# A change to a kernel

A Trainium2 kernel in raw Bass. Each change is traced through the code before it is run; then its result is given, and at the end why.

## The inputs

The reference program's inputs, by name, type and shape:

~~~text
L0_attn_x: float32 [2, 2048, 256]
L0_attn_qkv_w: float32 [768, 256]
L0_attn_qkv_b: float32 [768]
L0_attn_out_w: float32 [256, 256]
L0_attn_out_b: float32 [256]
L0_ffn_router_w0: float32 [256, 32]
L0_ffn_wg0: float32 [32, 256, 128]
L0_ffn_wu0: float32 [32, 256, 128]
L0_ffn_wd0: float32 [32, 128, 256]
L0_ffn_router_w1: float32 [256, 32]
L0_ffn_wg1: float32 [32, 256, 128]
L0_ffn_wu1: float32 [32, 256, 128]
L0_ffn_wd1: float32 [32, 128, 256]
L1_attn_Wq: float32 [256, 256]
L1_attn_Wk: float32 [256, 256]
L1_attn_Wv: float32 [256, 256]
L1_attn_Wb: float32 [256, 16]
L1_attn_Wg: float32 [256, 16]
L1_attn_Wo: float32 [256, 256]
L1_attn_bo: float32 [256]
L1_attn_ln1_g: float32 [256]
L1_attn_ln1_b: float32 [256]
L1_attn_ln2_g: float32 [256]
L1_attn_ln2_b: float32 [256]
L1_attn_w1: float32 [256, 1024]
L1_attn_b1: float32 [1024]
L1_attn_w2: float32 [1024, 256]
L1_attn_b2: float32 [256]
L1_ffn_norm_g: float32 [256]
L1_ffn_norm_b: float32 [256]
L1_ffn_slot_g: float32 [256]
L1_ffn_slot_b: float32 [256]
L1_ffn_scale: float32 [1]
L1_ffn_slot_embeds: float32 [16, 64, 256]
L1_ffn_Wg: float32 [16, 256, 512]
L1_ffn_bg: float32 [16, 512]
L1_ffn_Wu: float32 [16, 256, 512]
L1_ffn_bu: float32 [16, 512]
L1_ffn_Wd: float32 [16, 512, 256]
L1_ffn_bd: float32 [16, 256]
~~~

## The kernel

This version passes the check below. Parts that the changes do not touch are left out, as marked.

~~~python
from contextlib import ExitStack
import numpy as np
import concourse.bass as bass
from concourse import mybir
F32 = mybir.dt.float32
BF16 = mybir.dt.bfloat16
I32 = mybir.dt.int32
U32 = mybir.dt.uint32
ALU = mybir.AluOpType
ACT = mybir.ActivationFunctionType
X = mybir.AxisListType.X
P = 128
D = 256
KD = D // P
B = 2
# ... lines 16 to 19 left out
H = 16
HD = D // H
EPS = 1e-5
class Steps:
    def __init__(self, sem, per=1, ahead=2):
        self.sem, self.per, self.ahead = sem, per, ahead
    def prime(self, eng):
        eng.sem_inc(self.sem, self.per * self.ahead)
    def at(self, t, j=None):
        return t * self.per + (self.ahead * self.per + (self.per if j is None else j))
    def before(self, t, back=None):
        back = self.ahead if back is None else back
        return t * self.per + (self.ahead - back + 1) * self.per
class Transfers:
    def __init__(self, sems, per=1, soft=False):
        self.sems, self.per, self.primed, self.ring = sems, per, 0 if soft else 32, len(sems)
    def prime(self, eng):
        for s in self.sems:
            eng.sem_inc(s, 32 * self.per)
    def at(self, t, p):
        step = 32 // self.ring
        return t * (step * self.per) + (self.primed + 32 - step * p) * self.per
# ... lines 42 to 45 left out
    def before(self, t, p):
        step = 32 // self.ring
        return t * (step * self.per) + (32 - step * p) * self.per
# ... lines 49 to 65 left out
class Semaphores:
# ... lines 67 to 72 left out
    def take(self, name, soft=False):
        if soft:
            return self.lasting.enter_context(self.nc.semaphore(name))
# ... lines 76 to 80 left out
            def _(sp):
                for sem in self.taken:
                    sp.sem_clear(sem)
        self.ctx.close()
        self.taken = []
class Phase:
    def __init__(self, nc, name, sems):
        self.nc, self.name, self.sems, self.ctx = nc, name, sems, ExitStack()
# ... lines 89 to 93 left out
    def sb(self, name, shape, dt=F32):
        return self.ctx.enter_context(self.nc.sbuf_tensor(f"{self.name}_{name}", shape, dt))
    def ps(self, name, shape, dt=F32):
        return self.ctx.enter_context(self.nc.psum_tensor(f"{self.name}_{name}", shape, dt))
    def sem(self, name, soft=False):
        return self.sems.take(f"{self.name}_{name}", soft)
    def steps(self, name, per=1, ahead=2):
        return Steps(self.sem(name), per, ahead)
    def transfers(self, name, per=1, soft=False, ring=2):
# ... lines 103 to 111 left out
        def _(pool):
            pool.memset(ident[:, :], 0.0).then_inc(zeroed, 1)
            pool.wait_ge(zeroed, 1)
            pool.affine_select(out=ident[:, :], in_=ident[:, :], compare_op=ALU.not_equal, fill=1.0,
                               base=0, pattern=[[-1, P]], channel_multiplier=1).then_inc(made, 1)
            pool.wait_ge(made, 1)
# ... lines 118 to 141 left out
    both = np.stack([lay(cos), lay(sin)], axis=1)
# ... lines 143 to 148 left out
    N = NT // GT
# ... lines 150 to 181 left out
        block = ph.block()
        @block.sync
        def _(sp):
            x_landed.prime(sp)
            sp.dma_start(w_in[:, :, :], qkv_w.rearrange("(c p) d -> p c d", p=P)).then_inc(w_in_landed, 16)
            sp.dma_start(bias[:, :], row_broadcast(qkv_b)).then_inc(consts_in, 16)
            sp.dma_start(rope_sb[:, :, :, :], rope).then_inc(consts_in, 16)
            def load(t, p):
                sp.wait_ge(norm.sem, norm.before(t))
                hold(sp, gate)
                sp.dma_start(x_in[:, p, :, :], x[bass.ds(t * GP, GP), :].rearrange("(n q) c -> q n c", q=P)).then_inc(x_landed.sems[p], 32)
            staged(sp, N, load)
# ... lines 194 to 276 left out
        def _(act):
            w_kept.prime(act)
            xn_t_ready.prime(act)
            for c in range(WC):
                act.wait_ge(w_turned.sem, w_turned.at(c))
                nc.scalar.copy(w_t[:, :, c * P:(c + 1) * P],
                               ps_t[c % 2][:, 0:D].rearrange("q (k n) -> q k n", k=KD)).then_inc(w_kept.sem, 1)
            def keep(t, p):
                act.wait_ge(projected.sem, projected.before(t, 1))
                for k in range(KD):
                    act.wait_ge(turned.sem, turned.at(t, k + 1))
                    nc.scalar.copy(xn_t[:, k, :], ps_t[k][:, :]).then_inc(xn_t_ready.sem, 1)
            staged(act, N, keep)
def phase_attention(nc, sems, qk_sb, v_sb, o_sb, ident, ident_bf, zeros, slots_x, slots_y, zeroed):
# ... lines 291 to 309 left out
    with Phase(nc, "att", sems) as ph:
# ... lines 311 to 319 left out
        sums = ph.sb("sums", [P, NT, H])
# ... lines 321 to 350 left out
        block = ph.block()
# ... lines 352 to 374 left out
        def _(sp):
            zero_slots(nc, sp, zeros, slots_x, slots_y, zeroed)
            sp.wait_ge(zeroed, 16 * ZEROINGS)
        @block.gpsimd
        def _(pool):
# ... lines 380 to 402 left out
            def split_keys(n, h, p):
# ... lines 404 to 417 left out
                pool.tensor_copy(ks[:, :, 1:6:4, :], ks[:, :, 0:1, :].to_broadcast([P, ST, 2, HD])).then_inc(split_k.sem, 1)
                pool.tensor_copy(ks[:, :, 3, :], ks[:, :, 2, :]).then_inc(split_k.sem, 1)
            def copy_v(n, h, p):
# ... lines 421 to 423 left out
                pool.tensor_copy(v_h[:, p, :, 0:HD], v_sb[:, tiles, bass.ds(h * HD, HD)]).then_inc(v_copied.sem, 1)
# ... lines 425 to 440 left out
            def keep_sum(n, h, p, chunk):
# ... lines 442 to 445 left out
                pool.tensor_copy(o_sb[:, tiles, bass.ds(h * HD, HD)], part[:, :, 0:HD]).then_inc(o_out.sem, 1)
                pool.tensor_copy(sums[:, tiles, bass.ds(h, 1)], part[:, :, HD:HD + 1]).then_inc(o_out.sem, 1)
# ... lines 448 to 470 left out
        def _(pe):
# ... lines 472 to 507 left out
            def score(n, p, j, half):
# ... lines 509 to 511 left out
                pe.wait_ge(expd.sem, expd.at(n, j * NH + half - NH + 1))
# ... lines 513 to 576 left out
        def _(act):
# ... lines 578 to 594 left out
            def step(n, h, p, j, left, first):
                c, g = divmod(j, GS)
                if left >= 0:
                    for half in range(NH):
# ... lines 599 to 601 left out
                        nc.scalar.activation(prob[:, i % RING, :, :].rearrange("q a w -> q (a w)"), ps_s[half][:, :],
                                             ACT.Exp, scale=SCALE).then_inc(expd.sem, 1)
# ... lines 604 to 622 left out
        def _(v):
# ... lines 624 to 628 left out
            v.memset(v_h[:, :, :, HD:VW], 0.0).then_inc(set_up, 1)
            v.wait_ge(set_up, 3)
            v.memset(v_h[:, :, :, HD:HD + 1], 1.0).then_inc(set_up, 1)
# ... lines 632 to 671 left out
def phase_route(nc, sems, x, o_sb, out_w, out_b, routers, x1_sb, xn_sb, lg_sb, top_val, top_idx, ident):
    N = NT // GT
    with Phase(nc, "route", sems) as ph:
# ... lines 675 to 713 left out
        block = ph.block()
        @block.sync
        def _(sp):
            x_landed.prime(sp)
            sp.dma_start(w_in[:, :, :], out_w.rearrange("(c p) d -> p c d", p=P)).then_inc(consts_in, 16)
            sp.dma_start(bias[:, 0, :], row_broadcast(out_b)).then_inc(consts_in, 16)
            for g, r in enumerate(routers):
                sp.dma_start(r_w[:, :, g * E:(g + 1) * E], r.rearrange("(k p) e -> p k e", p=P)).then_inc(consts_in, 16)
            def load(t, p):
                sp.wait_ge(x1_ready.sem, x1_ready.before(t))
                hold(sp, gate)
                sp.dma_start(x_in[:, p, :, :], x[bass.ds(t * GP, GP), :].rearrange("(n q) c -> q n c", q=P)).then_inc(x_landed.sems[p], 32)
            staged(sp, N, load)
        @block.gpsimd
        def _(pool):
# ... lines 729 to 733 left out
            def add_bias(t, p):
                pool.wait_ge(x_landed.sems[p], x_landed.at(t, p))
                pool.tensor_tensor(x_in[:, p, :, :], x_in[:, p, :, :], bias[:, :, :].to_broadcast([P, GT, D]), ALU.add).then_inc(x_b_ready.sem, 1)
# ... lines 737 to 842 left out
        both = ph.sb("both", [P, NT, GE], BF16)
        before = ph.sb("before", [P, NT + 1, GE], BF16)
# ... lines 845 to 865 left out
        block = ph.block()
# ... lines 867 to 957 left out
        def _(act):
            act.wait_ge(step, n["shifted"])
            nc.scalar.activation(work[:, :, :, :], work[:, :, :, :], ACT.Exp).then_inc(exped, 1)
            nc.scalar.activation(gap[:, :, :, :], gap[:, :, :, :], ACT.Exp).then_inc(exped, 1)
        @block.tensor
        def _(pe):
            pe.wait_ge(made, 6)
            pe.wait_ge(step, n["before"])
            pe.matmul(ps_n[:, 0:GE], ones[:, :], before[:, NT, :], start=True, stop=True).then_inc(counted, 1)
            NB = 512 // GE
            for i, ps in enumerate(ps_w):
                pe.matmul(ps[:, :], tri[:, :], both[:, i * NB:(i + 1) * NB, :].rearrange("q t e -> q (t e)"),
                          start=True, stop=False)
                mm = pe.matmul(ps[:, :], ones[:, :], before[:, i * NB:(i + 1) * NB, :].rearrange("q t e -> q (t e)"),
                               start=False, stop=True)
            mm.then_inc(counted, 1)
        @block.gpsimd
        def _(pool):
            pool.iota(iota_e[:, :], pattern=[[1, E]], base=0, channel_multiplier=0,
                      allow_small_or_imprecise_dtypes=True).then_inc(made, 1)
            pool.iota(iota_t[:, :], pattern=[[1, TE]], base=0, channel_multiplier=0,
                      allow_small_or_imprecise_dtypes=True).then_inc(made, 1)
            pool.memset(ones[:, :], 1.0).then_inc(made, 1)
            pool.memset(tri[:, :], 1.0).then_inc(made, 1)
            pool.wait_ge(made, 4)
            pool.affine_select(out=tri[:, :], in_=tri[:, :], compare_op=ALU.is_gt, fill=0.0, base=0,
                               pattern=[[1, P]], channel_multiplier=-1).then_inc(made, 1)
            pool.nop().then_inc(made, 1)
# ... lines 986 to 1006 left out
    N = SLOT_TILES
# ... lines 1008 to 1032 left out
        block = ph.block()
# ... lines 1034 to 1058 left out
        def _(pool):
            if g == 0:
                for to in range(G):
                    scatter_tokens(pool, to, xn_sb, pos, slots_x, scattered[to])
                pool.wait_ge(scattered[G - 1], 16 * SCATTERS)
# ... lines 1064 to 1113 left out
        def _(v):
            for s in (h_ready, h_t_ready):
                s.prime(v)
            def multiply(t, p):
                v.wait_ge(silu.sem, silu.at(t))
                v.tensor_tensor(h[:, p % 2, :], gs[:, p % 2, :], ps_g[p % 2][:, HID:2 * HID], ALU.mult).then_inc(h_ready.sem, 1)
            def keep_h(t, p):
                v.wait_ge(h_turned.sem, h_turned.at(t))
                v.tensor_copy(h_t[:, p % 2, :], ps_h[p % 2][:, 0:P]).then_inc(h_t_ready.sem, 1)
            staged(v, N, multiply, keep_h, unroll=2 * GT)
PW = 3 * D + 2 * H
def phase_combine(nc, sems, x1_sb, z_sb, weight, pos, slots_y, w_qkv, w_bg, ln_g, ln_b, proj, ident):
    HALVES = ((0, 512), (512, PW))
    N = NT // GT
    NY = G * TOPK
    with Phase(nc, "comb", sems) as ph:
        w_in = ph.sb("w_in", [P, KD, PW])
        w_s = ph.sb("w_s", [P, KD, PW])
# ... lines 1132 to 1177 left out
        block = ph.block()
# ... lines 1179 to 1232 left out
        def _(v):
# ... lines 1234 to 1236 left out
            for k in range(KD):
                v.tensor_scalar(w_s[:, k, :], w_in[:, k, :], g_col[:, k:k + 1], None, ALU.mult).then_inc(scaled, 1)
                v.tensor_copy(b_wide[:, k, :], b_col[:, k:k + 1].to_broadcast([P, P])).then_inc(scaled, 1)
            v.wait_ge(scaled, 2 * KD)
            v.tensor_scalar(w_s[:, :, 0:D], w_s[:, :, 0:D], float(HD) ** -0.5, None, ALU.mult).then_inc(scaled, 1)
            v.tensor_scalar(w_in[:, :, 0:D], w_in[:, :, 0:D], float(HD) ** -0.5, None, ALU.mult).then_inc(scaled, 1)
# ... lines 1243 to 1338 left out
CL = 16
NC = T // CL
NCB = S // CL
HR = H // 2
LW = HR * CL
CPT = P // CL
def phase_gram(nc, sems, proj, gram, halves, ident):
    HC = P // 32
    with Phase(nc, "gram", sems) as ph:
# ... lines 1348 to 1364 left out
        block = ph.block()
# ... lines 1366 to 1410 left out
        def _(act):
            kept.prime(act)
            act.wait_ge(set_up, 3)
            def keep(t, p):
                act.wait_ge(turned.sem, turned.at(t))
                act.wait_ge(grams.sem, grams.before(t))
                nc.scalar.copy(k_t[:, p, :, :], ps_t[p][:, KD:2 * KD, :]).then_inc(kept.sem, 1)
                for e in range(2):
                    nc.scalar.activation(rhs[:, p, :, :, e, :].rearrange("q x c i -> q x c i"),
                                         ps_t[p][:, :, :].rearrange("q x (c i) -> q x c i", i=32),
                                         ACT.Copy, scale=halves[:, e:e + 1]).then_inc(kept.sem, 1)
            staged(act, NT, keep)
        @block.vector
        def _(v):
# ... lines 1425 to 1428 left out
            for e in range(2):
                v.tensor_reduce(halves[:, e:e + 1], by_block[:, e:CPT:2], X, ALU.add).then_inc(set_up, 1)
            v.wait_ge(set_up, 3)
            def select(t, p):
                v.wait_ge(stored.sems[p], stored.before(t, p))
                for pair in range(2):
                    got = ps_g[pair][:, :, 0:256].rearrange("q r (x i) -> q r x i", i=32)
                    v.wait_ge(grams.sem, grams.at(t, pair + 1))
                    v.tensor_scalar(tmp[:, pair], got[:, :, :, 0:CL], halves[:, 0:1], None, ALU.mult).then_inc(halved.sem, 1)
# ... lines 1438 to 1444 left out
def phase_lanes(nc, sems, proj, gram, t_p, factors):
    ROUNDS = 2 * B
    with Phase(nc, "lanes", sems) as ph:
# ... lines 1448 to 1452 left out
        gam = ph.sb("gam", [P, 2, HR, CL])
# ... lines 1454 to 1470 left out
        block = ph.block()
# ... lines 1472 to 1504 left out
        def _(act):
# ... lines 1506 to 1508 left out
            for r in range(ROUNDS):
# ... lines 1510 to 1512 left out
                for i in range(2):
                    own = slice(4 * i, 4 * i + 4)
# ... lines 1515 to 1519 left out
                for i in range(2):
                    own = slice(4 * i, 4 * i + 4)
                    nc.scalar.copy(by_head(fac[:, b, :, 0, :], p, i),
                                   gam[:, p, own, :].rearrange("q (f e) t -> q f e t", f=2)).then_inc(facs.sem, 1)
                    nc.scalar.copy(by_head(fac[:, b, :, 1, :], p, i),
                                   decay[:, p, :, own, CL - 1].rearrange("q t (f e) -> q f e t", f=2)).then_inc(facs.sem, 1)
        @block.gpsimd
        def _(pool):
# ... lines 1528 to 1534 left out
            for r in range(ROUNDS):
# ... lines 1536 to 1538 left out
                for t in range(1, CL):
                    if t > 1:
                        pool.wait_ge(decays.sem, decays.at(r, t - 1))
                    pool.tensor_tensor(decay[:, p, 0:t, :, t], decay[:, p, 0:t, :, t - 1],
                                       g[:, p, :, t].unsqueeze(1).to_broadcast([P, t, HR]), ALU.mult).then_inc(decays.sem, 1)
# ... lines 1544 to 1578 left out
def phase_mix(nc, sems, proj, t_p, factors, halves, w_q, gam_col, u_o, k_end, ident):
    LOADS = 4
    HALF = H // 2
    with Phase(nc, "mix", sems) as ph:
# ... lines 1583 to 1614 left out
        block = ph.block()
# ... lines 1616 to 1621 left out
        def _(sp):
# ... lines 1623 to 1640 left out
            def store(t, p):
# ... lines 1642 to 1647 left out
                sp.dma_start(k_end[bass.ds(t * P, P), :], k_out[:, p % 2].rearrange("q h d -> q (h d)")).then_inc(stored.sems[p % 2], 32)
# ... lines 1649 to 1652 left out
        def _(pool):
# ... lines 1654 to 1656 left out
            pool.tensor_copy(ends_wide[:, :, :, :], ends[:, :, :].unsqueeze(3).to_broadcast([P, B, H, HD])).then_inc(ends_wid, 1)
# ... lines 1658 to 1680 left out
        def _(pe):
# ... lines 1682 to 1689 left out
            def first(t, p):
# ... lines 1691 to 1694 left out
                for h in range(H):
                    for r in range(4):
                        own = slice(32 * r, 32 * r + 32)
                        mm = pe.matmul(ps_x[p % 2][own, 32 * h:32 * h + 32], wide[own, p % 2, place(h), :, :].rearrange("q a t -> q (a t)"),
                                       k_v[own, p % 2, h, :, :].rearrange("q a d -> q (a d)"), start=True, stop=True, skip_group_check=True)
                mm.then_inc(firsts.sem, 1)
            def second(t, p):
# ... lines 1702 to 1705 left out
                for h in range(H):
                    for r in range(4):
                        own = slice(32 * r, 32 * r + 32)
                        mm = pe.matmul(ps_y[p % 2][own, 32 * h:32 * h + 32], wide[own, p % 2, H + place(h), :, :].rearrange("q a t -> q (a t)"),
                                       nat[own, p, 0:2, h, :], start=True, stop=True, skip_group_check=True)
                mm.then_inc(seconds.sem, 1)
            def turn(t, p):
                pe.wait_ge(y_kept.sem, y_kept.at(t))
                pe.wait_ge(w_q_kept.sem, w_q_kept.before(t))
                for half in range(KD):
                    for i, a in enumerate((0, 3)):
                        c = (half * 2 + i) * P
                        mm = pe.transpose(ps_t[p % 2][:, c:c + P], nat[:, p, a, half * HALF:(half + 1) * HALF, :].rearrange("q h d -> q (h d)"), ident[:, :])
# ... lines 1719 to 1721 left out
        def _(act):
            for s in (wide_t, wide_p, x_kept, w_q_kept):
                s.prime(act)
            def widen(p, places, done):
                for e in range(2):
                    nc.scalar.activation(wide[:, p % 2, places, e, :], tp_in[:, p, places, :], ACT.Copy, scale=halves[:, e:e + 1]).then_inc(done.sem, 1)
            def widen_t(t, p):
                act.wait_ge(landed.sems[p], landed.at(t, p))
                act.wait_ge(firsts.sem, firsts.before(t))
                widen(p, slice(0, H), wide_t)
            def keep_x(t, p):
                act.wait_ge(seconds.sem, seconds.before(t))
                widen(p, slice(H, 2 * H), wide_p)
# ... lines 1735 to 1737 left out
                for a in range(2):
                    nc.scalar.copy(nat[:, p % 2, a, :, :], ps_x[p % 2].rearrange("q (h a d) -> q h a d", a=2, d=HD)[:, :, a, :]).then_inc(x_kept.sem, 1)
            def keep_w_q(t, p):
                act.wait_ge(turned.sem, turned.at(t))
                hold(act, gate)
                for half in range(KD):
                    nc.scalar.copy(w_q[:, half, bass.ds(t * CPT, CPT), :, :],
                                   ps_t[p % 2][:, half * 2 * P:(half + 1) * 2 * P].rearrange("q (a n t) -> q n a t", a=2, t=CL)).then_inc(w_q_kept.sem, 1)
            staged(act, NT, widen_t, idle, keep_x, idle, keep_w_q, unroll=LOADS)
            act.wait_ge(ends_turned, 1)
            nc.scalar.copy(gam_col[:, :, :].rearrange("q a (i n) -> q i a n", i=B),
# ... lines 1749 to 1751 left out
        def _(v):
            y_kept.prime(v)
            def keep_y(t, p):
                got = ps_y[p % 2].rearrange("q (h a d) -> q h a d", a=2, d=HD)
                v.wait_ge(seconds.sem, seconds.at(t))
                v.wait_ge(qk_scaled.sem, qk_scaled.at(t, 1))
                v.wait_ge(stored.sems[p], stored.before(t, p))
                v.wait_ge(turned.sem, turned.before(t))
                v.tensor_tensor(nat[:, p, 3, :, :], got[:, :, 0, :], q_gam[:, p % 2, :, :], ALU.subtract).then_inc(y_kept.sem, 1)
# ... lines 1761 to 1777 stand in the diff
        cleared = ph.sem("cleared")
        landed = ph.transfers("landed", 3 * SETS)
        fetched = ph.steps("fetched", 2 * SETS)
# ... lines 1781 to 1788 stand in the diff
            pass
        @block.sync
# ... lines 1791 to 1797 stand in the diff
                    hold(sp, gate)
                for s in range(SETS):
                    b, half = divmod(s, KD)
                    own = bass.ds(t * CB + b * NCB, CB)
                    cols = slice(half * P, (half + 1) * P)
                    rows = u_o.rearrange("(n t) a x -> n t a x", t=CL)[own]
                    for a in range(2):
                        sp.dma_start(u_in[32 * s + CL * a:32 * s + CL * (a + 1), p, :, :],
                                     rows[:, :, a, cols].rearrange("n t x -> t n x")).then_inc(landed.sems[p], 32)
                    sp.dma_start(k_in[32 * s:32 * s + CL, p, :, :],
                                 k_end.rearrange("(n t) x -> n t x", t=CL)[own][:, :, cols].rearrange("n t x -> t n x")).then_inc(landed.sems[p], 32)
            def store(t, p):
                for b in range(B):
                    sp.wait_ge(us[b].sem, us[b].at(t))
                    hold(sp, gate)
                for s in range(SETS):
                    b, half = divmod(s, KD)
                    sp.dma_start(o_dram.rearrange("(n t) x -> n t x", t=CL)[bass.ds(t * CB + b * NCB, CB)][:, :, half * P:(half + 1) * P].rearrange("n t x -> t n x"),
                                 u[32 * s + CL:32 * s + 2 * CL, p, :, :]).then_inc(stored.sems[p], 32)
            staged(sp, N, load, store)
            for t in (N - 2, N - 1):
                sp.wait_ge(stored.sems[t % 2], stored.at(t, t % 2))
        @block.gpsimd
        def _(pool):
# ... lines 1822 to 1849 stand in the diff
                                own = slice(32 * j, 32 * j + 32)
# ... lines 1851 to 1856 stand in the diff
                        for s in range(KD * b, KD * b + KD):
                            own = slice(32 * s, 32 * s + 32)
# ... lines 1859 to 1886 stand in the diff
                for c in range(CB):
                    for b in range(B):
                        own = slice(64 * b, 64 * b + 64)
                        v.wait_ge(w_s[b].sem, w_s[b].at(t, c + 1))
                        v.tensor_tensor(u[own, p, c, :].rearrange("q (j x) -> q j x", j=4), u_in[own, p, c, :].rearrange("q (j x) -> q j x", j=4),
                                        ps_w[own, :, 0:32], ALU.subtract).then_inc(us[b].sem, 1)
# ... lines 1893 to 1902 stand in the diff
    N = NT // GT
    with Phase(nc, "mlp", sems) as ph:
        wo_sb = ph.sb("wo_sb", [P, KD, D])
        w1_sb = ph.sb("w1_sb", [P, KD, FB, P])
        w2_sb = ph.sb("w2_sb", [P, FB, D])
        g_col = ph.sb("g_col", [P, KD])
        b_col = ph.sb("b_col", [P, KD])
        b1_col = ph.sb("b1_col", [P, FB])
        rows = ph.sb("rows", [P, 4, D])
        neg_half = ph.sb("neg_half", [P, GT])
# ... lines 1913 to 1957 left out
        block = ph.block()
        @block.sync
        def _(sp):
# ... lines 1961 to 1970 left out
            def load(t, p):
                sp.wait_ge(o_turned.sem, o_turned.before(t))
                hold(sp, gate)
                sp.dma_start(o_in[:, p, :, :], o_dram[bass.ds(t * GP, GP), :].rearrange("(n q) c -> q n c", q=P)).then_inc(o_landed.sems[p], 32)
# ... lines 1975 to 2057 left out
        def _(v):
# ... lines 2059 to 2067 left out
            def first(t, p):
# ... lines 2069 to 2073 left out
                v.tensor_tensor(y[:, p, :, :], y[:, p, :, :], rows[:, 0:1, :].to_broadcast([P, GT, D]), ALU.add).then_inc(ys.sem, 1)
# ... lines 2075 to 2089 left out
        def _(pool):
# ... lines 2091 to 2100 left out
            def first(t, p):
# ... lines 2102 to 2107 left out
                pool.tensor_tensor(base[:, p, :, :], base[:, p, :, :], rows[:, 1:2, :].to_broadcast([P, GT, D]), ALU.add).then_inc(bases.sem, 1)
            def last(t, p):
# ... lines 2110 to 2112 left out
                pool.tensor_tensor(xn[:, p, :, :], xn[:, p, :, :], rows[:, 2:3, :].to_broadcast([P, GT, D]), ALU.mult).then_inc(affine.sem, 1)
                pool.wait_ge(affine.sem, affine.at(t, 1))
                hold(pool, gate)
                pool.tensor_tensor(z_sb[:, bass.ds(t * GT, GT), :], xn[:, p, :, :], rows[:, 3:4, :].to_broadcast([P, GT, D]), ALU.add).then_inc(affine.sem, 1)
            staged(pool, N, idle, first, idle, last)
SE = 16
SPE = 64
# ... lines 2120 to 2122 left out
FT = F // P
def phase_soft_turn(nc, sems, xf_sb, xf_t, slot_embeds, slot_g, slot_b, scale, bg, bu, se_t, bias_cols, ident):
    N = NT // GT
    with Phase(nc, "sturn", sems) as ph:
# ... lines 2127 to 2142 left out
        fetched = ph.steps("fetched")
# ... lines 2144 to 2150 left out
        block = ph.block()
        HALVES = JT // GT
        @block.sync
        def _(sp):
            sp.dma_start(se[:, :, :, :].rearrange("q a n c -> q (a n) c"),
                         slot_embeds.rearrange("e s d -> (e s) d").rearrange("(n p) c -> p n c", p=P)).then_inc(consts_in, 16)
            sp.dma_start(rows[:, 0, :], row_broadcast(slot_g)).then_inc(consts_in, 16)
            sp.dma_start(rows[:, 1, :], row_broadcast(slot_b)).then_inc(consts_in, 16)
            sp.dma_start(scale_col[:, :], row_broadcast(scale)).then_inc(consts_in, 16)
            for i, vec in enumerate((bg, bu)):
                sp.dma_start(bias_rows[i * SE * FT:(i + 1) * SE * FT, :], vec.rearrange("e (f p) -> (e f) p", p=P)).then_inc(consts_in, 16)
        @block.scalar
        def _(act):
            fetched.prime(act)
            def fetch(t, p):
                act.wait_ge(turned.sem, turned.before(t))
                hold(act, gate)
                nc.scalar.copy(flat(xs[:, p]), flat(xf_sb[:, bass.ds(t * GT, GT), :])).then_inc(fetched.sem, 1)
            staged(act, N, fetch)
        @block.tensor
        def _(pe):
# ... lines 2172 to 2178 left out
            def turn(t, p):
                pe.wait_ge(fetched.sem, fetched.at(t))
# ... lines 2181 to 2211 left out
        def _(pool):
# ... lines 2213 to 2220 left out
            for a in range(HALVES):
                pool.wait_ge(norm.sem, norm.at(a))
                pool.tensor_tensor(sn[:, a], sn[:, a], rows[:, 0:1, :].to_broadcast([P, GT, D]), ALU.mult).then_inc(affine.sem, 1)
                pool.wait_ge(affine.sem, affine.at(a, 1))
                pool.tensor_tensor(sn[:, a], sn[:, a], rows[:, 1:2, :].to_broadcast([P, GT, D]), ALU.add).then_inc(affine.sem, 1)
def spread_column(pe, out, wide, ident):
    return pe.matmul(out, wide, ident[:, :], start=True, stop=True)
def phase_slot_stats(nc, sems, xf_t, se_t, neg_max, inv_sum, logits_t, ident):
    TB = S // GP
    with Phase(nc, "sstat", sems) as ph:
# ... lines 2231 to 2240 left out
        fetched = ph.steps("fetched")
# ... lines 2242 to 2244 left out
        sums = ph.steps("sums")
# ... lines 2246 to 2250 left out
        block = ph.block()
# ... lines 2252 to 2257 left out
        def _(sp):
            stored.prime(sp)
            def store(t, p, b):
                for i in range(TB):
                    sp.wait_ge(kept.sem, kept.at(t, i + 1))
                    hold(sp, gate)
                    sp.dma_start(logits_t[b * TB + i, bass.ds(t - b * JT, 1), :, :].rearrange("a q c -> q (a c)"),
                                 logit[:, p, i, :]).then_inc(stored.sems[p], 32)
            per_sequence(sp, store)
        @block.tensor
        def _(pe):
            for s in (logits, spread):
                s.prime(pe)
            def multiply(t, p, b):
                pe.wait_ge(fetched.sem, fetched.at(t))
# ... lines 2273 to 2286 left out
        def _(pool):
            for s in (fetched, widened):
                s.prime(pool)
            def fetch(t, p, b):
                pool.wait_ge(logits.sem, logits.before(t))
                hold(pool, gate)
                pool.tensor_copy(lhs[:, p, :, :], se_t[:, :, bass.ds(t * P - b * NS, P)]).then_inc(fetched.sem, 1)
            def widen(t, p, b):
# ... lines 2295 to 2297 left out
                pool.tensor_copy(wide[:, p, 0, :], neg_col[:, p, :].to_broadcast([P, P])).then_inc(widened.sem, 1)
                pool.tensor_copy(wide[:, p, 1, :], inv_col[:, p, :].to_broadcast([P, P])).then_inc(widened.sem, 1)
# ... lines 2300 to 2339 left out
def phase_dispatch(nc, sems, xf_sb, xf_t, se_t, neg_max, inv_sum, slots, token_neg_max, token_inv_sum):
    NB = NS // GP
    with Phase(nc, "disp", sems) as ph:
# ... lines 2343 to 2352 left out
        fetched = ph.steps("fetched")
# ... lines 2354 to 2358 left out
        sums = ph.steps("sums")
# ... lines 2360 to 2362 left out
        block = ph.block()
# ... lines 2364 to 2369 left out
        def _(pool):
            fetched.prime(pool)
            xs_ready.prime(pool)
            def fetch(t, p, b):
                pool.wait_ge(logits.sem, logits.before(t))
                hold(pool, gate)
                pool.tensor_copy(lhs[:, p, :, :], xf_t[:, :, bass.ds(t * P, P)]).then_inc(fetched.sem, 1)
                pool.wait_ge(added.sem, added.before(t))
                hold(pool, gate)
                pool.tensor_copy(xs[:, p, :], flat(xf_sb[:, bass.ds(t, 1), :])).then_inc(xs_ready.sem, 1)
            per_sequence(pool, fetch)
        @block.tensor
        def _(pe):
            for s in (logits, added):
                s.prime(pe)
            def multiply(t, p, b):
                pe.wait_ge(fetched.sem, fetched.at(t))
# ... lines 2387 to 2432 left out
        def _(act):
            for s in (exps, sums):
                s.prime(act)
            def exponent(t, p, b):
                act.wait_ge(shifts.sem, shifts.at(t))
                act.wait_ge(added.sem, added.before(t))
                nc.scalar.activation(probs[:, p, :], shifted[:, p, :], ACT.Exp).then_inc(exps.sem, 1)
                act.wait_ge(maxima.sem, maxima.at(t, 2))
                act.wait_ge(inverted.sem, inverted.before(t))
                nc.scalar.activation(ps_l[p][:, :], ps_l[p][:, :], ACT.Exp, bias=neg_col[:, p, :],
                                     accum_out=total[:, p, :]).then_inc(sums.sem, 1)
            per_sequence(act, exponent)
# ... lines 2445 to 2450 left out
def phase_soft_experts(nc, sems, slots, bias_cols, buffers, weights, landed, bd, slots_out, logit, logits_t, logits_in):
    wg_sb, wu_sb, wd_sb = buffers
    with Phase(nc, "sexp", sems) as ph:
# ... lines 2454 to 2458 left out
        ps_u = [ph.ps(f"ps_u{i}", [P, FT, P]) for i in range(2)]
# ... lines 2460 to 2462 left out
        fetched = ph.steps("fetched")
# ... lines 2464 to 2468 left out
        block = ph.block()
        @block.sync
        def _(sp):
            def load(t, p):
                sp.wait_ge(down.sem, down.before(t))
                hold(sp, gate)
                load_soft_expert(sp, t, p, buffers, weights, landed)
            for i in range(2):
                sp.dma_start(bd_sb[i * SPE:(i + 1) * SPE, :, :],
                             bd.rearrange("(j i) d -> i j d", i=2)[i:i + 1].to_broadcast([SPE, JT, D])).then_inc(bd_in, 16)
            staged(sp, SE - RING, load, first=RING, unroll=RING)
            for t in range(2):
                load_logits(sp, t, logit, logits_t, logits_in)
        @block.gpsimd
        def _(pool):
            fetched.prime(pool)
            def fetch(t, p):
                pool.wait_ge(hiddens.sem, hiddens.before(t))
                hold(pool, gate)
                pool.tensor_copy(cols[:, p, :, :], bias_cols[:, :, bass.ds(t, 1), :].rearrange("q i a f -> q i (a f)")).then_inc(fetched.sem, 1)
            staged(pool, SE, fetch)
# ... lines 2490 to 2514 left out
        def _(act):
            gelu.prime(act)
            def activate(t, p):
                act.wait_ge(fetched.sem, fetched.at(t))
                act.wait_ge(hiddens.sem, hiddens.before(t))
                for f in range(FT):
                    if f == 0:
                        act.wait_ge(up.sem, up.at(t, 1))
                    nc.scalar.activation(gated[:, p, f, :], ps_g[p][:, f, :], ACT.Gelu, bias=cols[:, p, 0, f:f + 1]).then_inc(gelu.sem, 1)
            staged(act, SE, activate)
        @block.vector
        def _(v):
# ... lines 2527 to 2537 left out
            def keep(t, p):
                own = slice(p * SPE, (p + 1) * SPE)
                v.wait_ge(down.sem, down.at(t))
                for b in range(B):
                    hold(v, gate)
                    tile = bass.ds((t - p) * (D // 2), D)
                    v.tensor_tensor(slots_out[own, b].rearrange("q j d -> q (j d)")[:, tile], ps_o[p][own, b, :],
                                    bd_sb[own].rearrange("q j d -> q (j d)")[:, tile], ALU.add).then_inc(kept.sem, 1)
            staged(v, SE, multiply, keep)
def phase_soft_combine(nc, sems, x_sb, logit, logits_t, logits_in, slots_out, token_neg_max, token_inv_sum, out, ident):
    N = NT // GT
    JG = 2
    JP = JT // JG
    with Phase(nc, "scomb", sems) as ph:
        wide = ph.sb("wide", [P, 2, GT, P])
        row = ph.sb("row", [P, 2, GP])
# ... lines 2554 to 2568 left out
        block = ph.block()
# ... lines 2570 to 2575 left out
        def _(sp):
            stored.prime(sp)
            for t in range(N):
                if t + 2 < N:
                    sp.wait_ge(exps.sem, exps.at(t))
                    load_logits(sp, t + 2, logit, logits_t, logits_in)
                sp.wait_ge(summed.sem, summed.at(t))
                sp.dma_start(out[t * GP:(t + 1) * GP, :].rearrange("(n q) c -> q n c", q=P),
                             res[:, t % 2, :, :]).then_inc(stored.sems[t % 2], 32)
            for t in (N - 2, N - 1):
                sp.wait_ge(stored.sems[t % 2], stored.at(t, t % 2))
        @block.gpsimd
        def _(pool):
            widened.prime(pool)
            def widen(t, p):
                pool.wait_ge(spread.sem, spread.before(t))
                hold(pool, gate)
                pool.tensor_copy(wide[:, p, :, :], token_neg_max[:, bass.ds(t * GT, GT)].unsqueeze(2).to_broadcast([P, GT, P])).then_inc(widened.sem, 1)
            staged(pool, N, widen)
# ... lines 2595 to 2632 left out
        def _(v):
            for s in (shifts, summed):
                s.prime(v)
            def shift(t, p, b):
                v.wait_ge(row_kept.sem, row_kept.at(t))
                v.wait_ge(logits_in.sems[p], logits_in.at(t, p))
                for i in range(JP):
                    pair = logit[:, p, i * JG:(i + 1) * JG, :]
                    v.tensor_tensor(pair, pair, row[:, p:p + 1, :].to_broadcast([P, JG, GP]), ALU.add).then_inc(shifts.sem, 1)
# ... lines 2642 to 2650 left out
def two_layers(nc, t, out):
    scratch = {}
    for name, shape in (("slots_x", [G * (SLOTS + P), D]), ("slots_y", [G * (SLOTS + P), D]), ("proj", [T, PW]),
                        ("gram", [T, 2 * H * CL]), ("t_p", [T, 2, 2, LW]), ("factors", [T, 2, H]),
                        ("u_o", [T, 2, D]), ("k_end", [T, D]), ("delta_out", [T, D]), ("logits_t", [NT // GT, JT, P, GP])):
        scratch[name] = nc.dram_tensor(name, shape, F32, kind="Internal").ap()
    slots_x, slots_y, proj, gram, t_p, factors, u_o, k_end, delta_out, logits_t = scratch.values()
# ... lines 2658 to 2661 left out
    with ExitStack() as sems, ExitStack() as whole:
        def held(ctx, name, shape, dt=F32):
            return ctx.enter_context(nc.sbuf_tensor(name, shape, dt))
# ... lines 2665 to 2667 left out
        ident = held(whole, "ident", [P, P])
        ident_bf = held(whole, "ident_bf", [P, P], BF16)
        layer = sems.enter_context(Semaphores(nc, sems))
        with Phase(nc, "id", layer) as ph:
            identity(nc, ph, ident)
        z_sb = held(whole, "z_sb", [P, NT, D])
        with ExitStack() as ctx:
# ... lines 2675 to 2677 left out
            phase_qkv(nc, layer, x, t["L0_attn_qkv_w"], t["L0_attn_qkv_b"], t["rope"], qk_sb, v_sb, ident)
            with nc.Block() as block:
                @block.vector
                def _(v):
                    v.tensor_copy(ident_bf[:, :], ident[:, :]).then_inc(set_up, 1)
                    v.memset(zeros[:, :], 0.0).then_inc(set_up, 1)
                    v.wait_ge(set_up, 2)
            phase_attention(nc, layer, qk_sb, v_sb, z_sb, ident, ident_bf, zeros, slots_x, slots_y, zeroed)
# ... lines 2686 to 2689 left out
        with ExitStack() as ctx:
# ... lines 2691 to 2694 left out
                def _(sp):
                    load_gate_up(sp, w_gu, *experts[0][:2], w_landed[0])
            with ExitStack() as routed:
# ... lines 2698 to 2700 left out
                phase_route(nc, layer, x, z_sb, t["L0_attn_out_w"], t["L0_attn_out_b"],
                            [t[f"L0_ffn_router_w{g}"] for g in range(G)], x_sb, z_sb, lg_sb, top_val, top_idx, ident)
                phase_slots(nc, layer, lg_sb, top_val, top_idx, weight, pos, tile_expert)
            w_d = held(ctx, "w_d", [P, E, D])
            for g in range(G):
                phase_experts(nc, layer, g, w_gu, w_d, experts[g], w_landed[g], z_sb, pos, scattered,
                              slots_x, slots_y, tile_expert, ident)
        phase_combine(nc, layer, x_sb, z_sb, weight, pos, slots_y, attn1("Wq", "Wk", "Wv"), attn1("Wb", "Wg"),
                      *attn1("ln1_g", "ln1_b"), proj, ident)
        layer.clear()
        with ExitStack() as ctx:
            halves = held(ctx, "halves", [P, 2])
            phase_gram(nc, layer, proj, gram, halves, ident)
            phase_lanes(nc, layer, proj, gram, t_p, factors)
            w_q = held(ctx, "w_q", [P, KD, NC, 2, CL])
# ... lines 2716 to 2722 stand in the diff
        se_t = held(whole, "se_t", [P, KD, NS])
        bias_cols = held(whole, "bias_cols", [P, 2, SE, FT])
        token_neg_max = held(whole, "token_neg_max", [P, NT])
        token_inv_sum = held(whole, "token_inv_sum", [P, NT])
        slots = held(whole, "slots", [P, KD, SE, B, SPE])
        phase_soft_turn(nc, layer, z_sb, xf_t, soft["slot_embeds"], soft["slot_g"], soft["slot_b"], soft["scale"],
                        soft["bg"], soft["bu"], se_t, bias_cols[:, :, :, :], ident)
        with ExitStack() as ctx:
            buffers = [held(ctx, "soft_wg", [P, RING, KD, F]), held(ctx, "soft_wu", [P, RING, KD, F]),
                       held(ctx, "soft_wd", [P, RING, FT, D])]
            weights = [soft["Wg"], soft["Wu"], soft["Wd"]]
            landed = Transfers([layer.take(f"soft_landed{p}") for p in range(RING)], 3, soft=True)
            with nc.Block() as block:
                @block.sync
                def _(sp):
                    for e in range(RING):
                        load_soft_expert(sp, e, e, buffers, weights, landed)
            with ExitStack() as dispatching:
                neg_max = held(dispatching, "neg_max", [P, B * NS])
                inv_sum = held(dispatching, "inv_sum", [P, B * NS])
                phase_slot_stats(nc, layer, xf_t, se_t, neg_max, inv_sum, logits_t, ident)
                phase_dispatch(nc, layer, z_sb, xf_t, se_t, neg_max, inv_sum, slots, token_neg_max, token_inv_sum)
            logit = xf_t[:, :, :].rearrange("q p (j c) -> q p j c", j=JT)
            logits_in = Transfers([layer.take(f"logits_in{p}", soft=True) for p in range(2)], soft=True)
            slots_out = z_sb[:, 0:B * JT, :].rearrange("q (b j) d -> q b j d", b=B)
            phase_soft_experts(nc, layer, slots, bias_cols, buffers, weights, landed, soft["bd"], slots_out,
                               logit, logits_t, logits_in)
        phase_soft_combine(nc, layer, x_sb, logit, logits_t, logits_in, slots_out, token_neg_max, token_inv_sum, out, ident)
# ... lines 2751 to 2764 left out
~~~

## The check

Each version is built for the chip and then run in the instruction-level simulator with its race detector on. The run must end, and the outputs must be finite and agree with the reference within bounds. A version can fail by a data race, a semaphore race, a deadlock, NaN or inf, wrong values, a read of memory that it has not written, or a refusal by the build. The simulator fills memory that was never written with NaN and refuses most reads of bytes that still belong to an earlier tile. The race detector takes semaphore waits and drains, with what follows from them, as order. Queue order serves between TensorE's matmuls and transposes, except in the row-tile case below; on another engine it does not order a compute instruction's write after an earlier compute instruction's read, whatever the distance. It also counts as data races, when nothing orders them, two engines on one PSUM bank and 32-partition quadrant, reads included; two matmuls from different row tiles of one tiling mode into one bank and quadrant; and two Pool instructions in which different Q7 cores both read or both write the same 16 partitions, the cores being counted from each operand's start partition. A wait on an engine's compute instruction covers its earlier compute instructions. Most reads of SBUF or PSUM bytes last written under another tensor's name are refused, padding included.

## Change 1, to the kernel above

~~~diff
--- before.py
+++ after.py
@@ -1761,17 +1761,18 @@
                 v.tensor_copy(nat[:, p, 2, :, :], got[:, :, 1, :]).then_inc(y_kept.sem, 1)
             staged(v, NT, keep_y)
 CB = 4
-def phase_chain(nc, sems, w_q, gam_col, halves, u_o, k_end, o_dram):
+def phase_chain(nc, sems, w_q, gam_col, halves, u_o, k_end, o_dram, ident):
     N = NCB // CB
     SETS = B * KD
     with Phase(nc, "chain", sems) as ph:
         w = ph.sb("w", [P, 2, SETS, CB, 2 * CL])
-        gam = ph.sb("gam", [P, 2, SETS, CB])
+        fade = ph.sb("fade", [P, 2, SETS, CB, 32])
+        eye = ph.sb("eye", [P, 32])
+        own_half = ph.sb("own_half", [P, 2, HD])
         u_in = ph.sb("u_in", [P, 2, CB, P])
         k_in = ph.sb("k_in", [P, 2, CB, P])
         u = ph.sb("u", [P, 2, CB, P])
         state = ph.sb("state", [P, 2, SETS, 2, HD])
-        faded = ph.sb("faded", [P, SETS, 2, HD])
         ps_w = ph.ps("ps_w", [P, 4, GP])
         ps_u = ph.ps("ps_u", [P, SETS, GP])
         gate = ph.sem("gate")
@@ -1781,8 +1782,7 @@
         w_s = [ph.steps(f"w_s{b}", CB) for b in range(B)]
         us = [ph.steps(f"us{b}", CB) for b in range(B)]
         k_us = [ph.steps(f"k_us{b}", CB) for b in range(B)]
-        fades = [ph.steps(f"fades{b}", KD * CB) for b in range(B)]
-        states = [ph.steps(f"states{b}", 2 * CB) for b in range(B)]
+        states = [ph.steps(f"states{b}", CB) for b in range(B)]
         stored = ph.transfers("stored", SETS)
         block = ph.block()
         def idle(t, p):
@@ -1791,7 +1791,7 @@
         def _(sp):
             for s in (landed, stored):
                 s.prime(sp)
-            sp.wait_ge(cleared, 2)
+            sp.wait_ge(cleared, 7)
             def load(t, p):
                 for b in range(B):
                     sp.wait_ge(k_us[b].sem, k_us[b].before(t))
@@ -1822,28 +1822,29 @@
             fetched.prime(pool)
             pool.memset(k_in[:, :, :, :], 0.0).then_inc(cleared, 1)
             pool.memset(state[:, :, :, :, :], 0.0).then_inc(cleared, 1)
+            pool.wait_ge(cleared, 7)
             def fetch(t, p):
                 for b in range(B):
                     pool.wait_ge(k_us[b].sem, k_us[b].before(t))
-                    pool.wait_ge(fades[b].sem, fades[b].before(t))
                 hold(pool, gate)
                 for s in range(SETS):
                     b, half = divmod(s, KD)
                     own = bass.ds(t * CB + b * NCB, CB)
                     pool.tensor_copy(w[:, p, s, :, :], w_q[:, half, own, :, :].rearrange("q n a t -> q n (a t)")).then_inc(fetched.sem, 1)
-                    pool.tensor_copy(gam[:, p, s, :], gam_col[:, half, own]).then_inc(fetched.sem, 1)
+                    pool.tensor_tensor(fade[:, p, s, :, :], eye[:, :].unsqueeze(1).to_broadcast([P, CB, 32]),
+                                       gam_col[:, half, own].unsqueeze(2).to_broadcast([P, CB, 32]), ALU.mult).then_inc(fetched.sem, 1)
             staged(pool, N, fetch)
         @block.tensor
         def _(pe):
             for s in w_s + k_us:
                 s.prime(pe)
-            pe.wait_ge(cleared, 2)
+            pe.wait_ge(cleared, 7)
             def chunks(t, p):
                 pe.wait_ge(fetched.sem, fetched.at(t))
                 pe.wait_ge(landed.sems[p], landed.at(t, p))
                 for c in range(CB):
                     for b in range(B):
-                        pe.wait_ge(states[b].sem, states[b].at(t, 2 * c))
+                        pe.wait_ge(states[b].sem, states[b].at(t, c))
                         hold(pe, gate)
                         for s in range(KD * b, KD * b + KD):
                             for j in range(4):
@@ -1851,6 +1852,11 @@
                                 mm = pe.matmul(ps_w[32 * s:32 * s + 32, j, 0:32], w[own, p, s, c, :],
                                                state[own, c % 2, s, :, :].rearrange("q e d -> q (e d)"), start=True, stop=True, skip_group_check=True)
                         mm.then_inc(w_s[b].sem, 1)
+                    for s in range(SETS):
+                        for j in range(4):
+                            own = slice(32 * j, 32 * j + 32)
+                            pe.matmul(ps_u[own, s, 0:32], fade[own, p, s, c, :], state[own, c % 2, s, :, :].rearrange("q e d -> q (e d)"),
+                                      start=True, stop=False, skip_group_check=True)
                     for b in range(B):
                         pe.wait_ge(us[b].sem, us[b].at(t, c + 1))
                         hold(pe, gate)
@@ -1859,28 +1865,18 @@
                             for j in range(4):
                                 cols = slice(32 * j, 32 * j + 32)
                                 mm = pe.matmul(ps_u[32 * j:32 * j + 32, s, 0:32], k_in[own, p, c, cols], u[own, p, c, cols],
-                                               start=True, stop=True, skip_group_check=True)
+                                               start=False, stop=True, skip_group_check=True)
                         mm.then_inc(k_us[b].sem, 1)
             staged(pe, N, chunks)
-        @block.scalar
-        def _(act):
-            for s in fades:
-                s.prime(act)
-            act.wait_ge(cleared, 2)
-            def chunks(t, p):
-                act.wait_ge(fetched.sem, fetched.at(t))
-                for c in range(CB):
-                    for b in range(B):
-                        act.wait_ge(states[b].sem, states[b].at(t, 2 * c))
-                        for s in range(KD * b, KD * b + KD):
-                            nc.scalar.activation(faded[:, s, :, :], state[:, c % 2, s, :, :], ACT.Copy,
-                                                 scale=gam[:, p, s, c:c + 1]).then_inc(fades[b].sem, 1)
-            staged(act, N, chunks)
         @block.vector
         def _(v):
             for s in us + states:
                 s.prime(v)
-            v.wait_ge(cleared, 2)
+            v.tensor_copy(own_half[:, :, :], halves[:, :].unsqueeze(2).to_broadcast([P, 2, HD])).then_inc(cleared, 1)
+            for j in range(4):
+                own = slice(32 * j, 32 * j + 32)
+                v.tensor_copy(eye[own, :], ident[own, own]).then_inc(cleared, 1)
+            v.wait_ge(cleared, 7)
             def chunks(t, p):
                 v.wait_ge(landed.sems[p], landed.at(t, p))
                 v.wait_ge(stored.sems[p], stored.before(t, p))
@@ -1893,10 +1889,9 @@
                     for b in range(B):
                         sets = slice(KD * b, KD * b + KD)
                         v.wait_ge(k_us[b].sem, k_us[b].at(t, c + 1))
-                        v.wait_ge(fades[b].sem, fades[b].at(t, KD * (c + 1)))
-                        for e in range(2):
-                            v.scalar_tensor_tensor(state[:, 1 - c % 2, sets, e, :], ps_u[:, sets, HD * e:HD * (e + 1)], halves[:, e:e + 1],
-                                                   faded[:, sets, e, :], ALU.mult, ALU.add).then_inc(states[b].sem, 1)
+                        v.tensor_tensor(state[:, 1 - c % 2, sets, :, :].rearrange("q s e d -> q s (e d)"), ps_u[:, sets, 0:32],
+                                        own_half[:, :, :].rearrange("q e d -> q (e d)").unsqueeze(1).to_broadcast([P, KD, 32]),
+                                        ALU.mult).then_inc(states[b].sem, 1)
             staged(v, N, chunks)
 FB = 4 * D // P
 def phase_mlp(nc, sems, o_dram, x_sb, z_sb, wo, bo, ln_g, ln_b, w1, b1, w2, b2, norm_g, norm_b, ident):
@@ -2716,7 +2711,7 @@
             gam_col = held(ctx, "gam_col", [P, KD, NC])
             phase_mix(nc, layer, proj, t_p, factors, halves, w_q, gam_col, u_o, k_end, ident)
             layer.clear()
-            phase_chain(nc, layer, w_q, gam_col, halves, u_o, k_end, delta_out)
+            phase_chain(nc, layer, w_q, gam_col, halves, u_o, k_end, delta_out, ident)
         phase_mlp(nc, layer, delta_out, x_sb, z_sb, *attn1("Wo", "bo", "ln2_g", "ln2_b", "w1", "b1", "w2", "b2"),
                   soft["norm_g"], soft["norm_b"], ident)
         xf_t = held(whole, "xf_t", [P, KD, T])
~~~

### Trace

1. The diff, hunk by hunk.
 - Signature and allocations: `phase_chain` takes `ident`. `gam` and `faded` go; `fade` [P,2,4,4,32], `eye` [P,32] and `own_half` [P,2,HD] come. `ps_w` and `ps_u` are unchanged.
 - Semaphores: `fades` goes; `states` falls from 2*CB to CB per step.
 - sync: the wait on `cleared` becomes 7.
 - gpsimd: waits 7, no longer waits on `fades`, and writes `fade` by `tensor_tensor` in place of the `gam` copy.
 - tensor: waits 7 and indexes `states` by c. A new loop of 16 matmuls goes into `ps_u` with start=True, and the `k_in` matmuls get start=False.
 - scalar: the block is removed.
 - vector: builds `own_half` and `eye`; the state update becomes one multiply by `own_half`.
 - call site: passes `ident`.

2. `cleared`. Pool adds 2 (two memsets). Vector adds 1 for `own_half` and 4 for `eye`, so 7 in all. Sync, pool, tensor and vector each wait for 7. Neither pool nor vector waits before its own increments, so no cycle arises. Only the full total is awaited, so no subset of increments can meet it.

3. `eye` and `own_half`. `v.tensor_copy(eye[own, :], ident[own, own])` reads the diagonal 32×32 block j on partitions 32j to 32j+31 and writes those same partitions. All 128 rows of `eye` are therefore written before 7 is reached. `own_half[q,e,d]` is `halves[q,e]`, with all P rows written. Pool reads `eye` only after `pool.wait_ge(cleared, 7)`, and vector reads `own_half` after its own wait for 7.

4. `states` counts. per=4 and ahead=2, so prime gives 8 and at(t,c)=4t+8+c. At t=0, c=0 the wait is 8, met by the prime. At c=1 it is 9, met by the update of chunk 0; at c=3 it is 11. At t=1, c=0 it is 12, after four updates. A middle trip t=2, c=2 asks for 18, which is 8 plus ten updates. The new loop gives exactly one increment per b per chunk. The counts fit.

5. The removed waits on `fades`. Pool formerly waited on them before overwriting `gam` and, through that, slot p. The reader of `fade` is now TensorE. `k_us[b].before(t)` waits for step t-2's last `k_in` matmul, which was issued after that step's fade matmuls; a wait on an engine's compute instruction covers its earlier compute instructions. Vector's overwrite of `state[:, 1 - c % 2]` had the scalar reads of that slot to respect. Now its readers are the w and fade matmuls of chunk c-1, covered by `v.wait_ge(k_us[b].sem, k_us[b].at(t, c + 1))`. No unmet wait on the removed semaphores is left in the printed lines.

6. Values. `fade[own,p,s,c,:]` is diag(gam) on block j, so `lhsT.T @ rhs` gives gam times state for rows 32j to 32j+31. Output partition and state partition agree. The old update was ps_u*halves + gam*state; the new one is (gam*state + k u)*halves. `state` starts at zero and has been masked ever since, so the two agree if `halves` holds 0 or 1, which its reduction over `by_block` suggests, though the writer of `by_block` is left out.

7. Accumulation bits. Does one start=True destroy another group's partial sum? `ps_u` is [P, SETS, GP]; if GP is 512, as the one-bank layout suggests (its line is left out), each s is one bank. The fade matmul with start=True covers bank s, quadrant j, 32 columns. The Trainium skill's PSUM page gives the zero region as the bank × the quadrants written, so the 16 fades clear 16 distinct regions. Each later `k_in` matmul, start=False, finds its bits set and adds. The arithmetic is sound provided the writes land in order.

8. Do they land in order, and from which row tiles? Take bank s=0, quadrant j=1.
 - Fade: `pe.matmul(ps_u[own, s, 0:32], fade[own, p, s, c, :], state[own, ...])` with own = 32:64. Operands start at partition 32, so row tile 1; output starts at partition 32, so column tile 1.
 - `k_in`: `pe.matmul(ps_u[32 * j:32 * j + 32, s, 0:32], k_in[own, p, c, cols], u[own, p, c, cols], start=False ...)` with own = slice(32*s, 32*s+32) = 0:32. Row tile 0, the same output quadrant 1, the same bank 0.
 Both are 32×32 tiles, one tiling mode. Only s = j shares a row tile; the other 12 of 16 pairs cross row tiles. Formerly bank s of `ps_u` was written by row tile s alone, and `ps_w` keeps bank j to row tile j.

9. Is there a semaphore between the two? What stands between is `pe.wait_ge(us[b].sem, us[b].at(t, c + 1))`. `us[b]` is incremented by vector after `v.wait_ge(w_s[b].sem, w_s[b].at(t, c + 1))`, and `w_s[b]` is incremented by the last w matmul of set b, issued before the fade loop. So the `us` wait covers the w matmuls, not the fades. The fades carry no `then_inc` at all. At t=0, c=0: `w_s[0]` and `w_s[1]` rise, vector computes `us`, and nothing in that chain requires a fade to have finished. The next increment on a matmul after the fades is `k_us[0]`, on the very matmuls in question.

10. Does queue order serve? The check excepts row tiles from TensorE's queue order, and the PSUM page warns that different row tiles may not access the same bank at once, raising a collision or giving silently wrong sums. `hold(pe, gate)` also stands between; its body is left out, and no printed line shows it draining the engine. On the printed lines the pair is unordered.

11. Remaining places. Fades of chunk c+1 against vector's read of `ps_u` in chunk c: the tensor queue first waits on `states[b].at(t, c+1)` for both b, which follows that read. Vector reads banks 0 and 1 for b=0 while TensorE writes banks 2 and 3 for b=1; disjoint. The state update has one PSUM input and one SBUF input. Pool's multiply has only SBUF operands. SBUF grows by under 4 KiB per partition.

12. Weighing. The one fault found is in the first chunk: fade and `k_in` matmuls from different row tiles write the same bank and quadrant of `ps_u` with no semaphore covering the fades. It does not depend on data, and it would be reported ahead of any wrong sum. The only doubt is the unseen body of `hold`. Forecast: a data race on PSUM.

Verdict before the run: it fails with a data race (chance of passing: 9 in 100).

### Result

The version failed with a data race.

~~~text
PsumBankConflict: PSUM bank conflict (core 0): PE WRITE(chain_ps_u) and the earlier PE WRITE(chain_ps_u) both use PSUM bank 4, partitions 32-63, and nothing orders them: the earlier instruction is PE instruction #16435 and engine PE is only synchronized with PE instructions through #16425. PSUM collision: two Tensor Engine matmuls from different row tiles (stationary operands at SBUF partitions 32 and 0, tiling mode 32x32) write the same PSUM bank quadrant (partitions 32-63 and 32-63) without ordering. The PE array runs different row tiles of one tiling mode concurrently; on trn2 this is NRT error 1004 (PSUM_COLLISION) at 4 or more fp32 columns per matmul and silently wrong sums at 1-2 columns.
Prior Instruction I-14012 :  PE Matmult out=[dt.float32@chain_ps_u_set+65536:[[2048, 32], [1, 32]]] in=[dt.float32@chain_state_set+8192:[[256, 32], [1, 32]], dt.float32@chain_fade_set+32768:[[1024, 32], [1, 32]]] start_tensor_calc=True stop_tensor_calc=False tile_size=(32, 32) tile_position=(32, 32) 
Current Instruction I-14032 :  PE Matmult out=[dt.float32@chain_ps_u_set+65536:[[2048, 32], [1, 32]]] in=[dt.float32@chain_u_set+32:[[1024, 32], [1, 32]], dt.float32@chain_k_in_set+32:[[1024, 32], [1, 32]]] start_tensor_calc=False stop_tensor_calc=True tile_size=(32, 32) tile_position=(0, 32) 
~~~

## Trying a fix

Steps 8 to 10 found it. The earlier PE write, I-14012, is the fade matmul at row tile 32. The current one, I-14032, is the `k_in` matmul at row tile 0. Both write `ps_u` bank 4, partitions 32-63. A wait must count the last fade before `k_in` begins.

~~~diff
--- before.py
+++ after.py
@@ -1784,4 +1784,5 @@
         k_us = [ph.steps(f"k_us{b}", CB) for b in range(B)]
         states = [ph.steps(f"states{b}", CB) for b in range(B)]
+        faded = ph.steps("faded", CB)
         stored = ph.transfers("stored", SETS)
         block = ph.block()
@@ -1837,5 +1838,5 @@
         @block.tensor
         def _(pe):
-            for s in w_s + k_us:
+            for s in w_s + k_us + [faded]:
                 s.prime(pe)
             pe.wait_ge(cleared, 7)
@@ -1856,6 +1857,8 @@
                         for j in range(4):
                             own = slice(32 * j, 32 * j + 32)
-                            pe.matmul(ps_u[own, s, 0:32], fade[own, p, s, c, :], state[own, c % 2, s, :, :].rearrange("q e d -> q (e d)"),
-                                      start=True, stop=False, skip_group_check=True)
+                            mm = pe.matmul(ps_u[own, s, 0:32], fade[own, p, s, c, :], state[own, c % 2, s, :, :].rearrange("q e d -> q (e d)"),
+                                           start=True, stop=False, skip_group_check=True)
+                    mm.then_inc(faded.sem, 1)
+                    pe.wait_ge(faded.sem, faded.at(t, c + 1))
                     for b in range(B):
                         pe.wait_ge(us[b].sem, us[b].at(t, c + 1))
~~~

The last of the 16 fades raises `faded`, and its wait covers the earlier fades before any `k_in` matmul. The prime gives 8 and chunk c at step t waits for 4t+9+c, exactly the prime plus the fades so far, so no deadlock follows. The change removed two `fades` semaphores, so one more fits. The next chunk's fades already follow both `states` waits. What remains is a hidden fault in values or in the left-out `staged` and `hold`. Chance of passing: 89 in 100.

The patched version passed the check.

The run confirms that the added order suffices for the check; the patched version was not run on a chip. The patch cures the fault: a completed fade is now counted before any `k_in` matmul. It gives up the overlap of set 0's `k_in` matmuls with later sets' fades, and keeps the whole change. The printed lines show no other place to mend. The hunks were tested only together.

## Why change 1 failed

The deciding rule, in the message and in the Trainium skill's PSUM page, is that different row tiles of one tiling mode may not write one bank and quadrant at once, queue order notwithstanding. Before the change bank s of `ps_u` was written by row tile s alone. A chip would be harmed where the two overlap: the page measured error 1004 at 4 or more columns, and these matmuls have 32.

The trace in hindsight. Steps 8 to 10 decided it, down to the very pair (s=0, j=1) and the uncovered fades. The message settles the doubt about the left-out body of `hold`: nothing in it orders the pair. It also settles the guess about GP in step 7: a row of 2048 fp32 elements over four sets gives 512, one bank each. Step 6 rested on the left-out writer of `by_block`; the patched version keeps the masked update and agrees with the reference, which supports it.

To carry over. When a matmul is added, in an accumulation group or not, compare the start partition of its stationary operand with those of the other matmuls that write the same bank and quadrant. If they lie in different row tiles of one tiling mode, look for something that orders the two: a drain between them, or a wait before the second that counts the completion of the first or of a later TensorE compute instruction, directly or through another engine that had waited for it.
